# A change to a kernel

A Trainium2 kernel in raw Bass. Each change is traced through the code before it is run; then its result is given, and at the end why.

## The inputs

From the reference program:

~~~python
kernel_name = 'mk_gnn_ffn_d2_gnn_r8_8fb75c'
~~~

The reference program's inputs, by name, type and shape:

~~~text
x: float32 [1250, 512]
src: int32 [20000]
dst: int32 [20000]
edge_weight: float32 [20000]
L0_gnn_eps: float32 []
L0_gnn_W1: float32 [512, 1024]
L0_gnn_b1: float32 [1024]
L0_gnn_g1: float32 [1024]
L0_gnn_be1: float32 [1024]
L0_gnn_W2: float32 [1024, 512]
L0_gnn_b2: float32 [512]
L0_gnn_g2: float32 [512]
L0_gnn_be2: float32 [512]
L0_ffn_gate_w: float32 [1, 512, 8]
L0_ffn_experts: float32 [8, 512, 512]
L1_gnn_weight: float32 [512, 512]
L1_ffn_rw: float32 [7, 512]
L1_ffn_rb: float32 [7]
L1_ffn_w1: float32 [8, 512, 2048]
L1_ffn_b1: float32 [8, 2048]
L1_ffn_w2: float32 [8, 2048, 512]
L1_ffn_b2: float32 [8, 512]
~~~

## The kernel

This version passes the check below. Parts that the changes do not touch are left out, as marked.

~~~python
from contextlib import ExitStack
import numpy as np
import concourse.bass as bass
from concourse import mybir
F32 = mybir.dt.float32
F32R = mybir.dt.float32r
F16 = mybir.dt.float16
BF16 = mybir.dt.bfloat16
I32 = mybir.dt.int32
ACT = mybir.ActivationFunctionType
ALU = mybir.AluOpType
X = mybir.AxisListType.X
N = 1250
D = 512
TR = 125
NT = N // TR
EVEN_ROWS = 112
KD = D // 128
EDGES = 20000
EB = 125
NB = EDGES // EB
EQ = NB // 2
WIN = 32
NW = -(-N // WIN)
NC = NT * 128
ND = NW * WIN
SLOTS = 4
GROUP = NW // NT
KEY = 2048
HID0 = 1024
KH0 = HID0 // 128
NE = 8
TOP = N // NE
PLACES = 160
NP = NE * PLACES
# ... lines 36 to 42 stand in the diff
SINKHORN = 8
BLOCKS = [(0, 418), (418, 834), (834, 1250)]
BW = 418
TBLOCKS = [(0, 418), (418, 836), (836, 1250)]
TBW = 418
SHIFTS = [26, 22, 18, 14, 10, 6, 2, 0]
HIGH = 5
DG_TOP, DG_STEP, DG_FIRST, DG_END = 0, 8, 16, 18
C_ID, C_ONE, C_BLK, C_TRI, C_LSEL, C_LONE, C_ROW = 0, 128, 256, 384, 512, 536, 539
C_I32, C_W2K, C_BLKNO, C_PLACE, C_FIRST, C_MASK, C_FAR, C_I10 = 540, 572, 612, 772, 780, 788, 868, 869
C_Q = C_I10 + NC
C_G = C_Q + 128
C_TOKEN = C_G + NG
C_END = C_TOKEN + 2 * NT
def shape_constants():
    c = np.zeros((128, C_END), np.float32)
    p = np.arange(128)
    c[:, C_ID:C_ID + 128] = np.eye(128)
    c[:, C_ONE:C_ONE + 128] = 1
    c[:, C_BLK:C_BLK + 128] = p[:, None] // 16 == p[None] // 16
    c[:, C_TRI:C_TRI + 128] = p[:, None] <= p[None]
    for depth in range(3):
        for e in range(NE):
            node, bit = 2**depth - 1 + (e >> (3 - depth)), (e >> (2 - depth)) & 1
            c[node, C_LSEL + 8 * depth + e] = 1 if bit else -1
            c[e, C_LONE + depth] = 0 if bit else 1
    c[:, C_ROW] = p
    c[:, C_I32:C_I32 + WIN] = np.arange(WIN)
    c[:, C_W2K:C_W2K + NW] = KEY * np.arange(NW)
    c[:, C_BLKNO:C_BLKNO + NB] = (2 * np.arange(EQ)[None] + np.arange(2)[:, None]).reshape(-1)
    c[:, C_PLACE:C_PLACE + NE] = PLACES * np.arange(NE)
    c[:, C_FIRST:C_FIRST + NE] = p[:, None] == 16 * np.arange(NE)
    c[:, C_MASK:C_MASK + NE * NT] = np.arange(NE * NT) % NT != 0
    c[:, C_FAR] = FAR + p
    i10 = np.full((NT, 128), -1.0)
    i10[:, :TR] = np.arange(N).reshape(NT, TR)
    c[:, C_I10:C_Q] = i10.reshape(-1)
    c[:, C_Q:C_G] = np.arange(128)
    c[:, C_G:C_TOKEN] = np.arange(NG)
    token = TR * np.arange(NT)[None] + p[:, None]
    c[:, C_TOKEN:] = np.stack([token // 128 * 128 - NOBODY, token % 128], 2).reshape(128, 2 * NT)
    digits = np.zeros((128, DG_END), np.float32)
    tried = np.zeros((128, len(SHIFTS) + 1), np.float32)
    for r, s in enumerate(SHIFTS):
        limit = 4 if r == len(SHIFTS) - 1 else 16
        used = p % 16 < limit - 1
        tried[:, r] = np.where(used, (p % 16 + 1) * 2.0**s, 0)
        digits[:, DG_TOP + r] = np.where(used, TOP, 2 * N)
# ... lines 91 to 96 left out
REG = X_AT + NT * D * 4
A1_END = REG + NT * ND * 4
XN_AT = REG + 6 * NT * ND + 2 * NT * D * 4 + 2 * KD * N * 4 + 4096
A0_BYTES = NT * ND * 2
ROWS = NT * D * 4
COLS = KD * N * 4
# ... lines 103 to 115 left out
        self.engine, self.semaphore, self.n = None, semaphore, 0
    def on(self, engine):
        self.engine = engine
        return self
    def mark(self, ins):
        ins.then_inc(self.semaphore, 1)
        self.n += 1
        return self.n
    def wait(self, n=None):
        self.engine.wait_ge(self.semaphore, self.n if n is None else n)
    def then(self, ins):
        n = self.mark(ins)
        self.wait()
        return n
# ... lines 130 to 134 left out
def phase_edges(nc, sem, g):
    room = Room(nc, g.scratch_at)
# ... lines 137 to 184 left out
    with nc.Block() as block:
        @block.sync
        def _(sp):
            for to, of in loads:
                sp.dma_start(to, of).then_inc(loaded, 16)
            sp.dma_start(i10f[:, :], g.consts_d[:, C_I10:C_Q]).then_inc(i10_loaded, 16)
# ... lines 191 to 197 left out
        def _(v):
# ... lines 199 to 207 left out
            s.mark(v.scalar_tensor_tensor(out=keyrem[:, 0, :], in0=win_i[:, :], scalar=float(KEY),
                                          in1=raw_i[:, 0, :], op0=ALU.mult, op1=ALU.add))
# ... lines 210 to 213 left out
            for a in range(4):
                at.spread = s.mark(v.tensor_scalar(spread[:, a, :], g.ones[0:EQ, 0:NW], extent[:, a:a + 1], None,
                                                   ALU.mult))
# ... lines 217 to 228 left out
            s.then(v.tensor_scalar(meets1[:, :], ext[:, 0], g.rowno[0:NW, :], None, ALU.is_le))
            s.then(v.scalar_tensor_tensor(out=meets[:, :], in0=ext[:, 1], scalar=g.rowno[0:NW, :],
                                          in1=meets1[:, :], op0=ALU.is_ge, op1=ALU.mult))
            s.mark(v.scalar_tensor_tensor(out=pick[:, 0, :], in0=meets[:, :], scalar=-256.0,
                                          in1=g.blkno[0:NW, :], op0=ALU.mult, op1=ALU.add))
            s.then(v.tensor_tensor(pick[:, 1, :], meets[:, :], g.blkno[0:NW, :], ALU.mult))
            s.mark(v.tensor_reduce(ends[:, 0:1], pick[:, 0, :], X, ALU.min))
            s.then(v.tensor_reduce(ends[:, 1:2], pick[:, 1, :], X, ALU.max))
            s.mark(v.tensor_scalar(lohi[:, 0:1], ends[:, 0:1], 256.0, float(NB - 1), ALU.add, ALU.min))
# ... lines 238 to 242 left out
            s.then(v.tensor_tensor(d[:, :, 0, :], rem16[:, :, :],
                                   iota16[:, :].unsqueeze(1).to_broadcast(shape), ALU.is_equal))
            s.mark(v.tensor_tensor(d[:, :, 3, :], d[:, :, 0, :], parts[:, :, 2:3].to_broadcast(shape), ALU.mult))
            for c in range(2):
                v.wait_ge(part_spread, c + 1)
                s.mark(v.tensor_tensor(d[:, :, 1 + c, :], d[:, :, 0, :], part16[:, c, :, :], ALU.mult))
# ... lines 249 to 285 left out
def phase_adjacency(nc, sem, g):
    room = Room(nc, g.scratch_at)
    S = room("src_onehot", [EB, SLOTS, NC], BF16)
# ... lines 289 to 312 left out
    with nc.Block() as block:
        @block.vector
        def _(v):
# ... lines 316 to 320 left out
            for w in range(NW):
                i, j = divmod(w, GROUP)
                lo, hi = bounds[j]
                for p in range(PAIRS):
                    v.wait_ge(used, w * PAIRS + p + 1)
                    for u in (2 * p, 2 * p + 1):
                        ins = v.tensor_scalar(S[:, u, :], g.i10[:, :], float(KEY * w),
                                              g.key[:, bass.ds(lo + u, 1)], ALU.add, ALU.is_equal)
                    ins.then_inc(made, 1)
                with v.Fori(lo + SLOTS, hi) as b:
                    v.wait_ge(more_used, v.snap(n))
                    v.tensor_scalar(S_more[:, :], g.i10[:, :], float(KEY * w), g.key[:, bass.ds(b, 1)],
                                    ALU.add, ALU.is_equal).then_inc(more_made, 1)
# ... lines 334 to 418 left out
class NormSteps:
# ... lines 420 to 423 left out
    def step(self, i):
# ... lines 425 to 430 left out
        if 0 <= i - self.LAG < NT:
# ... lines 432 to 435 left out
            v.scalar_tensor_tensor(out=g.shift[:, t:t + 1], in0=g.meanvar[:, t, 0:1], scalar=-1.0,
                                   in1=g.rstd[:, t:t + 1], op0=ALU.mult, op1=ALU.mult).then_inc(self.sems.ready, 1)
# ... lines 438 to 456 left out
def bn_scale_shift(v, s, g, var, dev, n, mean, var_ap, bias, gamma, beta, scale, shift, scratch):
# ... lines 458 to 462 left out
    s.then(v.tensor_tensor(scale, scratch[3], gamma, ALU.mult))
    s.then(v.tensor_tensor(scratch[1], scratch[1], scale, ALU.mult))
def phase_gnn0(nc, sem, g):
# ... lines 466 to 469 left out
    R = g.rows_cut
# ... lines 471 to 473 left out
    W2_first = Room(nc, A1_END + A0_BYTES + 8 * 4096)("W2_cut_first", [128, 2, 2, D], F32R)
    W2_rest = Room(nc, A1_END + A0_BYTES + 2 * ROWS + COLS)("W2_cut_rest", [128, KH0 - 2, 2, D], F32R)
    room = Room(nc, A1_END + 2 * COLS)
# ... lines 477 to 479 left out
    cut = sem("g0_cut")
# ... lines 481 to 524 left out
    with nc.Block() as block:
# ... lines 526 to 539 left out
        def _(q):
# ... lines 541 to 547 left out
            q.tensor_tensor(g.gate_part[:, :, :], by_tile, g.rstd[:, :].unsqueeze(2).to_broadcast(shape),
                            ALU.mult).then_inc(gate_step, 1)
            q.tensor_tensor(g.gate_base[:, :, :], g.shift[:, :].unsqueeze(2).to_broadcast(shape),
                            gate_sum.unsqueeze(1).to_broadcast(shape), ALU.mult).then_inc(gate_step, 1)
# ... lines 552 to 670 left out
        def _(v):
# ... lines 672 to 718 left out
            v.scalar_tensor_tensor(out=g.shift[:, :], in0=g.meanvar[:, :, 0], scalar=-1.0, in1=g.rstd[:, :],
                                   op0=ALU.mult, op1=ALU.mult).then_inc(shifted, 1)
# ... lines 721 to 723 left out
            for t in range(NT):
                v.wait_ge(r_lo, t + 1)
                v.wait_ge(residual, t + 1)
                v.tensor_scalar(g.xn[:, t, :], g.xn[:, t, :], g.eps0[0:TR, :], None, ALU.mult).then_inc(scaled, 1)
# ... lines 728 to 765 left out
        for k in range(KD):
            ins = cut_products(t, out, (g.gthi[:, k, c], g.gtlo[:, k, c]),
                               (g.WThi[:, k, :], g.WTlo[:, k, :]), k == 0, k == KD - 1)
        return ins
    return produce
def turn_groups():
    return [(t, c, min(4, NT - c)) for t in range(NT) for c in range(t, NT, 4)]
TURNS = len(turn_groups())
TURNS_IN_SINKHORN = SINKHORN + 2
assert TURNS == TURNS_IN_SINKHORN + len(SHIFTS)
def turn_bank(i):
    return 2 * (i % 3) if i < TURNS_IN_SINKHORN else 5
def turn_tensor(t, g, turned, moved, i):
    r, c0, n = turn_groups()[i]
    if i >= TURNS_IN_SINKHORN:
        t.wait_ge(moved, 2 * i)
    elif i >= 3:
        t.wait_ge(moved, 2 * (i - 2))
    for j in range(n):
        t.transpose(g.psum[0:TR, turn_bank(i), j * TR:(j + 1) * TR],
                    g.A1T[0:TR, c0 + j, r * TR:(r + 1) * TR], g.ident[0:TR, 0:TR])
        ins = t.transpose(g.psum[0:TR, turn_bank(i) + 1, j * TR:(j + 1) * TR],
                          g.A1T[0:TR, r, (c0 + j) * TR:(c0 + j + 1) * TR], g.ident[0:TR, 0:TR])
    ins.then_inc(turned, 1)
def turn_scalar(a, g, turned, moved, i):
    r, c0, n = turn_groups()[i]
    a.wait_ge(turned, i + 1)
    a.activation(g.A1T[0:TR, r, c0 * TR:(c0 + n) * TR], g.psum[0:TR, turn_bank(i), 0:n * TR],
                 ACT.Copy).then_inc(moved, 1)
    a.wait_ge(moved, 2 * i + 1)
    a.activation(g.A1T[0:TR, c0:c0 + n, r * TR:(r + 1) * TR],
                 g.psum[0:TR, turn_bank(i) + 1, 0:n * TR].rearrange("p (c w) -> p c w", c=n),
                 ACT.Copy).then_inc(moved, 1)
def phase_route(nc, sem, g, produce, rows):
    room = Room(nc, g.route_at)
    gT = g.gT
    P16 = room("plan_sixteen_times", [TR, NT, NE, 16], F32)
    above_c = room("above_candidate", [128, N], F32)
    assert room.next <= g.route_end
    room = Room(nc, g.route_at2)
    gates = room("gates", [TR, NT, NE], F32)
    gate_shift = room("gate_shift", [TR, NT, NE], F32)
    tables = room("place_tables", [128, C_END - C_Q], F32)
    tables16 = room("place_tables_bf16", [128, C_TOKEN - C_Q], BF16)
    hot_place = room("place_onehot", [TR, NT, 128], BF16)
# ... lines 811 to 816 stand in the diff
    plan = room("plan", [TR, NT, NE], F32)
    rank, chosen = (room(name, [TR, NE, NT], F32) for name in ("rank", "chosen"))
    above, equal, active = (room(name, [TR, NE, NT], BF16) for name in ("above", "equal", "active"))
    ident16, ones16, upto16, blk16 = (room(name, [128, 128], BF16) for name in (
        "identity_bf16", "ones_bf16", "upto_bf16", "groups_bf16"))
    step16 = room("digit_steps_bf16", [128, DG_END - DG_STEP], BF16)
    small = Room(nc, g.route_small)
    colsum = small("colsum", [TR, NE], F32)
    rcol = small("rcol", [TR, NE], F32)
    rowsum = small("rowsum", [TR, NT], F32)
    rrow = small("rrow", [TR, NT], F32)
    bits = small("threshold_bits", [128, 1], I32)
    low_bits = small("threshold_low_bits", [128, 1], I32)
    cand = small("candidate_bits", [128, 1], I32)
    count = small("count", [128, 1], F32)
    enough = small("enough", [128, 1], BF16)
    diag = small("threshold_diag", [128, NE], F32)
    need = small("need", [TR, NE], F32)
    place = small("place", [TR, NT], F32)
    is_out = small("is_out", [TR, NT], F32)
    at = Record()
    at.tried = [None] * len(SHIFTS)
    produced = sem("c_produced")
    added = sem("c_added")
    stats = g.norm.next_rows()
    normed = sem("c_normed")
    gated = sem("r_gated")
    copied = sem("r_copied")
    to_sum = sem("r_to_sum")
    moved = sem("r_moved")
    to_count = sem("r_to_count")
    counted = sem("r_counted")
    back = sem("r_back")
    applied = sem("r_applied")
    turned_a = sem("r_turned_a")
    moved_a = sem("r_moved_a")
    tables_in = sem("r_tables_in")
    tables_cut = sem("r_tables_cut")
    w_hi = sem("r_w_hi")
    w_lo = sem("r_w_lo")
    V = g.psum[:, 0:5, 0:2 * TR]
    by_expert = plan[:, :, :].rearrange("p t e -> p e t")
    def flat(ap):
        return ap.rearrange("p e t -> p (e t)")
    def make_bf16(v, s):
        for to, of in ((ident16, g.ident), (ones16, g.ones), (blk16, g.blk16)):
# ... lines 863 to 865 left out
    with nc.Block() as block:
        @block.vector
        def _(v):
            s = g.steps.on(v)
            lo, hi = BLOCKS[0]
            for d in range(KD // 2, KD):
                at.scaled = s.mark(v.tensor_scalar(g.yT[:, d, lo:hi], g.yT[:, d, lo:hi], g.bn.scale[:, d:d + 1],
                                                   g.bn.shift[:, d:d + 1], ALU.mult, ALU.add))
# ... lines 874 to 898 left out
            s.mark(v.tensor_tensor(gates[:, :, :], gates[:, :, :], g.rstd[:, :].unsqueeze(2).to_broadcast(shape),
                                   ALU.mult))
            s.then(v.tensor_tensor(gate_shift[:, :, :], g.shift[:, :].unsqueeze(2).to_broadcast(shape),
                                   g.x_gates[:, NT * NE:(NT + 1) * NE].unsqueeze(1).to_broadcast(shape), ALU.mult))
            s.then(v.tensor_tensor(gates[:, :, :], gates[:, :, :], gate_shift[:, :, :], ALU.add))
            s.then(v.tensor_scalar(plan[:, :, :], gates[:, :, :], FLOOR, None, ALU.max))
            for i in range(SINKHORN):
# ... lines 906 to 909 left out
                s.then(v.tensor_tensor(plan[:, :, :], plan[:, :, :], rcol[:, :].unsqueeze(1).to_broadcast([TR, NT, NE]),
                                       ALU.mult))
                s.then(v.tensor_reduce(rowsum[:, :], plan[:, :, :], X, ALU.add))
                s.then(v.reciprocal(rrow[:, :], rowsum[:, :]))
                s.then(v.tensor_tensor(plan[:, :, :], plan[:, :, :], rrow[:, :].unsqueeze(2).to_broadcast([TR, NT, NE]),
                                       ALU.mult))
# ... lines 916 to 918 left out
            for r, shift in enumerate(SHIFTS):
# ... lines 920 to 930 left out
                v.tensor_scalar(enough[:, :], count[:, :], g.digits[:, DG_TOP + r:DG_TOP + r + 1], float(2**shift),
                                ALU.is_ge, ALU.mult).then_inc(to_count, 1)
# ... lines 933 to 936 left out
            at.threshold = s.mark(v.tensor_scalar(diag[:, :], g.first16[:, :], bits[:, :].bitcast(F32), None, ALU.mult))
            v.wait_ge(back, 1)
            least = g.psum[0:TR, 7, 0:NE].unsqueeze(2).to_broadcast([TR, NE, NT])
            s.mark(v.tensor_tensor(above[:, :, :], by_expert, least, ALU.is_gt))
            at.compared = s.mark(v.tensor_tensor(equal[:, :, :], by_expert, least, ALU.is_equal))
            v.wait_ge(back, 2)
            s.mark(v.tensor_reduce(need[:, :], g.psum[0:TR, 7, 0:NE * NT].rearrange("p (e t) -> p e t", e=NE),
                                   X, ALU.add))
            def running():
                s.then(v.tensor_tensor_scan(flat(rank[:, :, :]), g.not_first_tile[0:TR, :],
                                            g.psum[0:TR, 6, 0:NE * NT], 0.0, ALU.mult, ALU.add))
                s.then(v.tensor_tensor(flat(rank[:, :, :]), flat(rank[:, :, :]), g.psum[0:TR, 5, 0:NE * NT],
                                       ALU.add))
            running()
            s.then(v.tensor_scalar(need[:, :], need[:, :], -1.0, float(TOP), ALU.mult, ALU.add))
            s.then(v.tensor_tensor(rank[:, :, :], rank[:, :, :], need[:, :].unsqueeze(2).to_broadcast([TR, NE, NT]),
                                   ALU.is_le))
            s.then(v.tensor_tensor(rank[:, :, :], rank[:, :, :], equal[:, :, :], ALU.mult))
            s.then(v.tensor_tensor(chosen[:, :, :], above[:, :, :], rank[:, :, :], ALU.add))
            at.active = s.mark(v.scalar_tensor_tensor(out=active[:, :, :], in0=by_expert, scalar=0.5,
                                                      in1=chosen[:, :, :], op0=ALU.is_gt, op1=ALU.mult))
            s.then(v.tensor_reduce(is_out[:, :], chosen[:, :, :].rearrange("p e t -> p t e"), X, ALU.add))
            s.then(v.tensor_scalar(is_out[:, :], is_out[:, :], 1.0, None, ALU.add))
            s.then(v.reciprocal(is_out[:, :], is_out[:, :]))
            v.wait_ge(back, 3)
            running()
            s.then(v.tensor_tensor(rank[:, :, :], rank[:, :, :],
                                   g.place0[0:TR, :].unsqueeze(2).to_broadcast([TR, NE, NT]), ALU.add))
            s.then(v.tensor_tensor(rank[:, :, :], rank[:, :, :], active[:, :, :], ALU.mult))
            s.then(v.tensor_reduce(place[:, :], rank[:, :, :].rearrange("p e t -> p t e"), X, ALU.max))
            s.then(v.tensor_scalar(place_i[:, :], place[:, :], -1.0, None, ALU.add))
            s.mark(v.tensor_single_scalar(digits_i[:, 0, :], place_i[:, :], 127, ALU.bitwise_and))
            s.then(v.tensor_single_scalar(digits_i[:, 1, :], place_i[:, :], 7, ALU.logical_shift_right))
            s.then(v.tensor_copy(digits[:, :, :], digits_i[:, :, :]))
            v.wait_ge(tables_cut, 1)
            s.then(v.tensor_tensor(hot_group[:, :, :], digits[:, 1, :].unsqueeze(2).to_broadcast([TR, NT, NG]),
                                   tables16[0:TR, C_G - C_Q:C_TOKEN - C_Q].unsqueeze(1).to_broadcast([TR, NT, NG]),
                                   ALU.is_equal))
            numbers = tables[0:TR, C_TOKEN - C_Q:].rearrange("p (t a) -> p t a", a=2)
            s.mark(v.tensor_tensor(token_part[:, :, :, :], hot_group[:, :, :].unsqueeze(3).to_broadcast([TR, NT, NG, 2]),
                                   numbers.unsqueeze(2).to_broadcast([TR, NT, NG, 2]), ALU.mult))
            at.hot = s.mark(v.tensor_tensor(hot_place[:, :, :], digits[:, 0, :].unsqueeze(2).to_broadcast([TR, NT, 128]),
                                            tables16[0:TR, 0:128].unsqueeze(1).to_broadcast([TR, NT, 128]),
                                            ALU.is_equal))
            s.mark(v.scalar_tensor_tensor(out=g.share[:, :], in0=place[:, :], scalar=1.0, in1=is_out[:, :],
                                          op0=ALU.min, op1=ALU.mult))
            v.wait_ge(back, 4)
# ... lines 984 to 990 stand in the diff
                b, d = divmod(j, KD)
                lo, hi = BLOCKS[b]
                ins = t.matmul(g.psum[0:NE, 4 + b, 0:hi - lo], g.gate[:, d, :], g.yT[:, d, lo:hi],
                               start=d == 0, stop=d == KD - 1)
                if d == KD - 1:
                    ins.then_inc(gated, 1)
            def gate_turn(b):
                t.wait_ge(copied, b + 1)
                for i in ((0, 1, 2), (3, 4, 5), (6, 7, 8, 9))[b]:
                    ins = t.transpose(g.psum[0:TR, 7, i * NE:(i + 1) * NE], gT[:, i * TR:(i + 1) * TR],
                                      g.ident[0:NE, 0:NE])
                return ins
            for i in range(NT):
                if i == 0:
                    t.wait_ge(g.steps.semaphore, at.applied)
                    t.wait_ge(applied, 2)
                elif i in (3, 6):
                    t.wait_ge(applied, 2 + KD * (i // 3))
                if i >= 4:
                    t.wait_ge(added, i - 3)
                produce(t, i, g.psum[0:TR, i % 4, :]).then_inc(produced, 1)
                if 3 <= i < 9:
                    gate_part(2 * i - 6)
                    gate_part(2 * i - 5)
            gate_turn(0)
            gate_turn(1)
            gate_turn(2).then_inc(moved, 1)
            t.wait_ge(added, NT)
            turn_tensor(t, g, turned_a, moved_a, 0)
            for i in range(SINKHORN):
                t.wait_ge(to_sum, i + 1)
                t.matmul(g.psum[0:TR, 6, 0:NE], g.ones[0:TR, 0:TR], colsum[:, :], start=True,
                         stop=True).then_inc(moved, 1)
                turn_tensor(t, g, turned_a, moved_a, 1 + i)
            turn_tensor(t, g, turned_a, moved_a, 1 + SINKHORN)
            t.wait_ge(g.steps.semaphore, at.steps_made)
            for c in range(2):
                t.matmul(g.psum[:, 7, 16 + c:17 + c], ident16[:, :],
                         step16[:, DG_FIRST - DG_STEP + c:DG_FIRST - DG_STEP + c + 1], start=c == 0, stop=False,
                         skip_group_check=True)
            t.wait_ge(g.steps.semaphore, at.planned)
            t.wait_ge(moved_a, 2 * TURNS_IN_SINKHORN)
            for i in range(NT):
                ins = t.transpose(g.psum[:, i // 2, i % 2 * TR:(i % 2 + 1) * TR],
                                  P16[:, i, :, :].rearrange("p e c -> p (e c)"), g.ident[0:TR, 0:TR])
# ... lines 1036 to 1058 left out
            for i in range(NT):
                ins = t.matmul(g.psum[:, 0, 0:2 * NG], hot_place[:, i, :],
                               token_part[:, i, :, :].rearrange("p g a -> p (g a)"), start=i == 0, stop=i == NT - 1)
            ins.then_inc(back, 1)
        @block.scalar
        def _(a):
            def apply(b, d):
                lo, hi = BLOCKS[b]
                a.activation(g.yT[:, d, lo:hi], g.yT[:, d, lo:hi], ACT.Relu, bias=g.bn.shift[:, d:d + 1],
                             scale=g.bn.scale[:, d:d + 1]).then_inc(applied, 1)
            def cut_w(e, k):
                a.wait_ge(g.w_loaded[e], 16)
                a.activation((g.ewhi0, g.ewhi1)[e][:, k, :], g.eraw[:, e, k, :], ACT.Copy).then_inc(w_hi, 1)
            for d in range(KD // 2):
                apply(0, d)
            for d in range(KD):
                apply(1, d)
            for i in range(NT + 2):
                j = i - 2
                if i < NT:
                    deviation(a, g, stats, i)
                if i in (1, 2):
                    apply(2, 2 * i - 2)
                    apply(2, 2 * i - 1)
                if 0 <= j < NT:
                    a.wait_ge(stats.ready, stats.after(j))
                    norm_rows(a, g, rows, j).then_inc(normed, 1)
                if i in (3, 5, 7):
                    b = (i - 3) // 2
                    lo, hi = BLOCKS[b]
                    a.wait_ge(gated, b + 1)
                    a.activation(gT[:, lo:hi], g.psum[0:NE, 4 + b, 0:hi - lo], ACT.Copy).then_inc(copied, 1)
            for i in range(TURNS):
                turn_scalar(a, g, turned_a, moved_a, i)
                if i < 2 * KD:
                    cut_w(i // KD, i % KD)
        @block.gpsimd
        def _(q):
            q.wait_ge(tables_in, 16)
            q.tensor_copy(tables16[:, :], tables[:, 0:C_TOKEN - C_Q]).then_inc(tables_cut, 1)
        @block.sync
        def _(sp):
            for e in range(2):
                sp.dma_start(g.eraw[:, e], g.experts[e].rearrange("(k p) d -> p k d", p=128)).then_inc(
                    g.w_loaded[e], 16)
            sp.dma_start(tables[:, :], g.consts_d[:, C_Q:C_END]).then_inc(tables_in, 16)
# ... lines 1105 to 1110 stand in the diff
                    g.w_loaded[e], 16)
class Gather1:
    RING = 3
    def __init__(self, sem, g):
        self.g = g
        self.hi_cut = sem("g1_hi")
        self.lo_cut = sem("g1_lo")
        self.used = sem("g1_used")
        self.summed = sem("g1_summed")
        self.t_hi = sem("g1_thi")
        self.t_lo = sem("g1_tlo")
        self.order = [(b, k) for b in range(3) for k in range(NT)]
    def scalar_chunk(self, a, i):
        g, (b, k) = self.g, self.order[i]
        lo, hi = BLOCKS[b]
        if i >= self.RING:
            a.wait_ge(self.used, i - self.RING + 1)
        a.activation(g.a1hi[:, i % self.RING, 0:hi - lo], g.A1T[0:TR, k, lo:hi], ACT.Copy).then_inc(self.hi_cut, 1)
    def scalar_drain(self, a, b):
        g, (lo, hi) = self.g, BLOCKS[b]
        a.wait_ge(self.summed, b + 1)
        for d in range(KD):
            a.activation(g.gthi[:, d, lo:hi], g.psum[:, b % 2 * 4 + d, 0:hi - lo], ACT.Copy).then_inc(self.t_hi, 1)
    def scalar_rest(self, a):
        for i in range(NT, 3 * NT):
            if i % NT == 2:
                self.scalar_drain(a, i // NT - 1)
            self.scalar_chunk(a, i)
        self.scalar_drain(a, 2)
    def vector_chunk(self, v, i):
        g, (b, k) = self.g, self.order[i]
        lo, hi = BLOCKS[b]
        v.wait_ge(self.hi_cut, i + 1)
        v.tensor_tensor(g.a1lo[:, i % self.RING, 0:hi - lo], g.A1T[0:TR, k, lo:hi],
                        g.a1hi[:, i % self.RING, 0:hi - lo].bitcast(F32), ALU.subtract).then_inc(self.lo_cut, 1)
    def vector_drain(self, v, b):
        g, (lo, hi) = self.g, BLOCKS[b]
        for d in range(KD):
            v.wait_ge(self.t_hi, b * KD + d + 1)
            v.tensor_tensor(g.gtlo[:, d, lo:hi], g.psum[:, b % 2 * 4 + d, 0:hi - lo],
                            g.gthi[:, d, lo:hi].bitcast(F32), ALU.subtract).then_inc(self.t_lo, 1)
    def vector_rest(self, v):
        for i in range(NT, 3 * NT):
            if i % NT == 3:
                self.vector_drain(v, i // NT - 1)
            self.vector_chunk(v, i)
        self.vector_drain(v, 2)
    def tensor(self, t, rows_cut):
        g = self.g
        for i, (b, k) in enumerate(self.order):
            lo, hi = BLOCKS[b]
            if b == 0:
                t.wait_ge(rows_cut, k + 1)
            if k == 0 and b == 2:
                t.wait_ge(self.t_lo, KD)
            t.wait_ge(self.lo_cut, i + 1)
            for d in range(KD):
                f = slice(d * 128, (d + 1) * 128)
                ins = cut_products(t, g.psum[:, b % 2 * 4 + d, 0:hi - lo], (g.r1hi[:, k, f], g.r1lo[:, k, f]),
                                   (g.a1hi[:, i % self.RING, 0:hi - lo], g.a1lo[:, i % self.RING, 0:hi - lo]),
                                   k == 0, k == NT - 1)
            ins.then_inc(self.used, 1)
            if k == NT - 1:
                t.matmul(g.psum[:, b % 2 * 4 + 3, 0:2], g.zeros[:, :], g.zeros[:, 0:2], start=False,
                         stop=True, skip_group_check=True).then_inc(self.summed, 1)
def phase_experts(nc, sem, g):
    turned = sem("x_turned")
    x_hi = sem("x_hi")
    x_lo = sem("x_lo")
    w_hi = sem("x_whi")
    w_lo = sem("x_wlo")
    summed = sem("x_summed")
    copied = sem("x_copied")
    stored = [sem("x_stored0"), sem("x_stored1"), sem("x_stored2"), sem("x_stored3")]
    fetched = [sem(f"x_fetched{i}") for i in range(NT // 2)]
    back = [sem(f"x_back{i}") for i in range(NG // 2 + 1)]
    owners_out = sem("x_owners_out")
    owners_in = sem("x_owners_in")
    added = sem("x_added")
    stats = g.norm.next_rows()
    normed = sem("x_normed")
    r_hi = sem("x_rhi")
    r_lo = sem("x_rlo")
    w2_in = sem("x_w")
    wt = sem("x_wt")
    wt_hi = sem("x_wt_hi")
    wt_lo = sem("x_wt_lo")
    gather = Gather1(sem, g)
    def arrival(i):
        return i if i < 2 else 1 + i // 2
    def cut_buffers(e):
        return (g.ewhi0, g.ewlo0) if e % 2 == 0 else (g.ewhi1, g.ewlo1)
# ... lines 1203 to 1209 stand in the diff
                                     bounds_check=N - 1, oob_is_err=False).then_inc(back[arrival(i)], 16)
            for i in range(NG // 2 + 1):
                q.wait_ge(back[i], 16 if i < 2 else 32)
            q.wait_ge(owners_in, 16)
            for c in range(2 * NE):
# ... lines 1215 to 1221 stand in the diff
                         allow_slow_non_contiguous=True).then_inc(owners_out, 16)
            sp.wait_ge(owners_out, 16)
            sp.dma_start(g.owner_by_chunk[:, :], g.owner_d.rearrange("(c p) a -> p (c a)", p=CH),
                         allow_slow_non_contiguous=True).then_inc(owners_in, 16)
            for c in range(2 * NE):
                if c % 2 == 0 and 4 <= c // 2 + 3 < NE:
                    e = c // 2 + 3
                    sp.wait_ge(w_lo, e - 3)
                    sp.dma_start(g.eraw[:, e % 2], g.experts[e].rearrange("(k p) d -> p k d", p=128)).then_inc(
                        g.w_loaded[e % 2], 16)
                if c == NG:
                    sp.wait_ge(x_lo, NG)
# ... lines 1234 to 1240 stand in the diff
                                 token_rows[lo:hi, t:t + 2, :]).then_inc(fetched[t // 2], 16)
        @block.scalar
        def _(a):
            def cut_w(e):
                a.wait_ge(g.w_loaded[e % 2], 16 * (e // 2 + 1))
                a.wait_ge(summed, 2 * (e - 1))
                a.activation(cut_buffers(e)[0][:, :, :], g.eraw[:, e % 2], ACT.Copy).then_inc(w_hi, 1)
            def cut_x(i):
                a.wait_ge(turned, i + 1)
                a.activation(g.gxhi[:, :, i * 128:(i + 1) * 128],
                             g.psum[:, i % 4, :].rearrange("p (k c) -> p k c", k=KD), ACT.Copy).then_inc(x_hi, 1)
            cut_x(0)
            cut_x(1)
            for e in range(NE):
                if 1 <= e < NE - 1:
                    cut_w(e + 1)
                for h in range(2):
                    c = 2 * e + h
                    a.wait_ge(summed, c + 1)
                    if c >= 4:
                        a.wait_ge(stored[c % 4], 16 * (c // 4))
                    a.activation(g.y_rows[:, c % 4, :], g.psum[0:CH, 4 + c % 4, :], ACT.Copy).then_inc(copied, 1)
                    if c + 2 < NG:
                        cut_x(c + 2)
            for k in range(KD):
                a.wait_ge(wt, k + 1)
                a.activation(g.WThi[:, k, :], g.psum[:, k, :], ACT.Copy).then_inc(wt_hi, 1)
            for t in range(NT + 2):
                if t >= 2:
                    a.wait_ge(stats.ready, stats.after(t - 2))
                    norm_rows(a, g, g.xn1, t - 2).then_inc(normed, 1)
                    a.wait_ge(normed, t - 1)
                    a.activation(g.r1hi[:, t - 2, :], g.xn1[:, t - 2, :], ACT.Copy).then_inc(r_hi, 1)
                    gather.scalar_chunk(a, t - 2)
                if t < NT:
                    deviation(a, g, stats, t)
            gather.scalar_rest(a)
        @block.vector
        def _(v):
            def cut_w(e):
                hi, lo = cut_buffers(e)
                v.wait_ge(w_hi, e - 1)
                v.tensor_tensor(lo[:, :, :], g.eraw[:, e % 2], hi[:, :, :].bitcast(F32),
                                ALU.subtract).then_inc(w_lo, 1)
            s = g.steps.on(v)
# ... lines 1286 to 1292 left out
            for e in range(NE):
                if 1 <= e < NE - 1:
                    cut_w(e + 1)
                for i in (2 * e + 2, 2 * e + 3):
                    if i < NG:
# ... lines 1298 to 1303 left out
            for t in range(NT + 3):
                if t < NT:
                    v.wait_ge(fetched[t // 2], 32)
                    v.scalar_tensor_tensor(out=g.x_rows[:, t, :], in0=g.fetched_rows[:, t, :],
                                           scalar=g.share[:, t:t + 1], in1=g.x_rows[:, t, :],
                                           op0=ALU.mult, op1=ALU.add).then_inc(added, 1)
# ... lines 1310 to 1318 left out
        def _(t):
# ... lines 1320 to 1329 left out
            for e in range(NE):
# ... lines 1331 to 1333 left out
                for h in range(2):
# ... lines 1335 to 1344 left out
                    if c + 2 < NG:
# ... lines 1346 to 1360 left out
def tree_buffers(nc, g, low, middle, high):
    room = Room(nc, low)
    xf_at = room.next
    g.xf = room("f_xT", [128, KD, NPAD], F32)
    over = Room(nc, xf_at)
    g.w2hi = over("w2_hi", [128, 2, 2, D], F32R)
    g.w2lo = over("w2_lo", [128, 2, 2, D], F32R)
    g.b2b = over("b2_by_token", [128, 2, D], F32)
    room.next = max(room.next, over.next)
# ... lines 1370 to 1381 left out
    room = Room(nc, middle)
# ... lines 1383 to 1385 left out
    g.hhi = room("hidden_hi", [128, 4, N], F32R)
    hidden_at = room.next
    g.hlo = room("hidden_lo", [128, 4, N], F32R)
    g.hid = Room(nc, hidden_at)("hidden", [128, 4, N], F32)
    g.middle_end = room.next
    room = Room(nc, high)
    g.raw1 = room("w1_raw", [128, KD, 256], F32)
    raw2_at = room.next
    g.raw2 = room("w2_raw", [128, 2, D], F32)
# ... lines 1395 to 1400 left out
    g.node_z = room("node_z", [7, N], F32)
# ... lines 1402 to 1405 left out
def phase_tree(nc, sem, g, produce, rows):
# ... lines 1407 to 1450 left out
    PRODUCTS = counts("D B1 C1 A1 A2 E B2 A3 B3 A4 F B4 A5 B5 C2 A6")
# ... lines 1452 to 1515 left out
    with nc.Block() as block:
# ... lines 1517 to 1552 left out
        def _(q):
# ... lines 1554 to 1589 left out
            q.tensor_tensor(g.pairs[:, :, :].rearrange("p t (n b) -> p t n b", n=2),
                            g.branch[:, :, :, 0:1].to_broadcast([TR, NT, 2, 2]), by_node[:, :, 1:3, :],
                            ALU.mult).then_inc(leaf_step, 1)
            q.wait_ge(leaf_step, 1)
            q.tensor_tensor(g.leaf[:, :, :].rearrange("p t (n b) -> p t n b", n=4),
                            g.pairs[:, :, :].unsqueeze(3).to_broadcast([TR, NT, 4, 2]), by_node[:, :, 3:7, :],
                            ALU.mult).then_inc(leaf_made, 1)
# ... lines 1597 to 1599 left out
        def _(a):
# ... lines 1601 to 1699 left out
            for G in range(1, GROUPS):
                copy(G, "P6", "D", 0, 1, BX)
# ... lines 1702 to 1890 left out
        def _(v):
# ... lines 1892 to 1959 left out
            def add_b2(Q):
# ... lines 1961 to 1966 left out
                for i in B2_TILES[Q % 4]:
# ... lines 1968 to 1971 left out
                    v.scalar_tensor_tensor(out=g.x_rows[:, i, :], in0=g.b2b[0:TR, e % 2, :],
                                           scalar=g.leaf[:, i, e:e + 1], in1=g.x_rows[:, i, :],
                                           op0=ALU.mult, op1=ALU.add).then_inc(b2_added, 1)
            def add_y(Q, i):
# ... lines 1976 to 1981 left out
                v.scalar_tensor_tensor(out=g.x_rows[:, i, :], in0=g.psum[0:TR, i % Y_BANKS, :],
                                       scalar=g.leaf[:, i, e:e + 1], in1=g.x_rows[:, i, :],
                                       op0=ALU.mult, op1=ALU.add).then_inc(y_added, 1)
# ... lines 1985 to 1991 left out
            def less_both(to, a, b):
                v.scalar_tensor_tensor(out=to, in0=a, scalar=-1.0, in1=b, op0=ALU.mult,
# ... lines 1994 to 2002 left out
            v.memset(g.xf[:, :, N:NPAD], 0.0).then_inc(x_pad, 1)
# ... lines 2004 to 2141 left out
def gnn_ffn_kernel(nc, x, src, dst, edge_weight, gnn0_eps, gnn0_W1, gnn0_b1, gnn0_g1, gnn0_be1, gnn0_W2,
                   gnn0_b2, gnn0_g2, gnn0_be2, gate_w, experts, gnn1_weight, rw, rb, w1, b1, w2, b2,
                   consts_d, bits_d, out):
    with ExitStack() as ctx:
# ... lines 2146 to 2165 left out
        g.rowno = g.small[:, C_ROW:C_ROW + 1]
# ... lines 2167 to 2189 left out
        g.token_of = keep("token_of_place", [128, NG], I32)
        g.owner_of = keep("owner_of_place", [128, NG], I32)
# ... lines 2192 to 2205 left out
        bn.d = keep("bn_rdev", [128, KH0], F32)
        bn.scale = keep("bn_scale", [128, KH0], F32)
        bn.shift = keep("bn_shift", [128, KH0], F32)
        g.route_small = keep.next
        assert keep.next + 32 * 20 <= X_AT, keep.next
        g.x_rows = Room(nc, X_AT)("x_rows", [TR, NT, D], F32)
        room = Room(nc, REG)
        g.A1T = room("A1T", [128, NT, ND], F32)
        g.A0T = room("A0T", [128, NT, ND], BF16)
        g.D_all = room("dst_onehot", [EB, NB + SLOTS, 4, WIN], BF16)
        g.D_flat = g.D_all[:, :, :, :].rearrange("p b a w -> p (b a w)")
        g.i10 = room("i10", [EB, NC], F16)
        g.scratch_at = room.next
        g.xn = Room(nc, XN_AT)("xn", [TR, NT, D], F32)
        phase_edges(nc, sem, g)
        phase_adjacency(nc, sem, g)
        room = Room(nc, A1_END + A0_BYTES)
        g.rows_cut = room("xn_hi_lo", [TR, NT, 2, D], F32R)
        g.thi = room("hT_hi", [128, KD, N], F32R)
        g.tlo = room("hT_lo", [128, KD, N], F32R)
        g.a0chunk = room("A0_chunk", [TR, 2, BW], F32R)
        g.gate_part = room("gate_part", [TR, NT, NE], F32)
        assert room.next <= XN_AT
        g.h1 = Room(nc, A1_END)("h1", [128, KH0, N], F32)
        g.y_at = A1_END + A0_BYTES + 2 * ROWS
        g.yT = Room(nc, g.y_at)("yT", [128, KD, N], F32)
        g.W2_raw = Room(nc, XN_AT + 4096)("W2_raw", [128, KH0, D], F32)
        phase_gnn0(nc, sem, g)
        room = Room(nc, A1_END)
        g.eraw = room("expert_raw", [128, 2, KD, D], F32)
        g.ewhi0 = room("expert_hi0", [128, KD, D], F32R)
        g.ewlo0 = room("expert_lo0", [128, KD, D], F32R)
        places_at = room.next
        g.c_rows = room("c_rows", [TR, NT, D], F32)
        g.route_at, g.route_end, g.route_at2 = room.next, g.y_at, g.y_at
        assert room.next <= g.y_at
        room = Room(nc, g.y_at + COLS)
        g.gT = room("gates_T", [NE, N], F32)
        room = Room(nc, places_at)
        g.g_rows = room("rows_by_place", [128, NG, D], F32)
        fetched_at = room.next
        g.gxhi = room("xT_by_place_hi", [128, KD, NP], F32R)
        g.gxlo = room("xT_by_place_lo", [128, KD, NP], F32R)
        g.ewhi1 = room("expert_hi1", [128, KD, D], F32R)
        g.ewlo1 = room("expert_lo1", [128, KD, D], F32R)
# ... lines 2251 to 2257 stand in the diff
        phase_route(nc, sem, g, turn_y(g), g.c_rows)
        room = Room(nc, A1_END)
        g.xn1 = Room(nc, room.next)("d_rows", [TR, NT, D], F32)
        room.next += ROWS
        rows_end = room.next
        g.WThi = room("WT_hi", [128, KD, D], F32R)
        g.WTlo = room("WT_lo", [128, KD, D], F32R)
        g.gthi = room("aggT_hi", [128, KD, N], F32R)
        g.gtlo = room("aggT_lo", [128, KD, N], F32R)
        assert room.next >= fetched_at + ROWS
        g.r1hi = room("d_rows_hi", [TR, NT, D], F32R)
        f_rows_at = room.next - ROWS
        g.r1lo = room("d_rows_lo", [TR, NT, D], F32R)
        g.a1hi = room("A1_hi", [TR, 3, BW], F32R)
        g.a1lo = room("A1_lo", [TR, 3, BW], F32R)
        g.W_rows = Room(nc, places_at + KD * D * 4)("W_rows", [128, KD, D], F32)
        phase_experts(nc, sem, g)
        tree_buffers(nc, g, REG, rows_end, f_rows_at + ROWS)
        assert g.low_end <= rows_end and g.middle_end <= f_rows_at + ROWS
        f_rows = Room(nc, f_rows_at)("f_rows", [TR, NT, D], F32)
        phase_tree(nc, sem, g, project(g), f_rows)
def kernel(**inputs):
    import concourse.bacc as bacc
    from concourse.bass_utils import run_bass_kernel_spmd
    nc = bacc.Bacc("TRN2", target_bir_lowering=False, num_devices=1)
    names = {
        "gnn0_eps": "L0_gnn_eps", "gnn0_W1": "L0_gnn_W1", "gnn0_b1": "L0_gnn_b1", "gnn0_g1": "L0_gnn_g1",
        "gnn0_be1": "L0_gnn_be1", "gnn0_W2": "L0_gnn_W2", "gnn0_b2": "L0_gnn_b2", "gnn0_g2": "L0_gnn_g2",
        "gnn0_be2": "L0_gnn_be2", "gate_w": "L0_ffn_gate_w", "experts": "L0_ffn_experts",
        "gnn1_weight": "L1_gnn_weight", "rw": "L1_ffn_rw", "rb": "L1_ffn_rb", "w1": "L1_ffn_w1",
        "b1": "L1_ffn_b1", "w2": "L1_ffn_w2", "b2": "L1_ffn_b2",
    }
    consts, bits = shape_constants()
    arrays, drams = {}, {}
    for name in INPUTS:
        a = {"consts_d": consts, "bits_d": bits}.get(name)
        if a is None:
            a = np.ascontiguousarray(inputs[names.get(name, name)])
            a = a.reshape(1) if a.ndim == 0 else a
        arrays["in_" + name] = a
        drams[name] = nc.dram_tensor("in_" + name, a.shape, mybir.dt.from_np(a.dtype), kind="ExternalInput").ap()
    drams["out"] = nc.dram_tensor("out_rows", (N, D), F32, kind="ExternalOutput").ap()
    gnn_ffn_kernel(nc, **drams)
    got = run_bass_kernel_spmd(nc, [arrays], core_ids=[0])
    return got.results[0]["out_rows"]
~~~

## The check

Each version is built for the chip and then run in the instruction-level simulator with its race detector on. The run must end, and the outputs must be finite and agree with the reference within bounds. A version can fail by a data race, a semaphore race, a deadlock, NaN or inf, wrong values, a read of memory that it has not written, or a refusal by the build. The simulator fills memory that was never written with NaN and refuses most reads of bytes that still belong to an earlier tile.

## Change 1, to the kernel above

~~~diff
--- before.py
+++ after.py
@@ -36,7 +36,7 @@
 CH = PLACES // 2
 NG = NP // 128
 FAR = 3000
-NOBODY = 2048
+NOBODY = NG * 128
 HID1 = 2048
 EPS = 1e-5
 FLOOR = 1e-10
@@ -811,6 +811,8 @@
     hot_group = room("group_onehot", [TR, NT, NG], BF16)
     token_part = room("token_by_group", [TR, NT, NG, 2], BF16)
     token = room("token_of_place_f32", [128, NG], F32)
+    spare = room("spare_row", [128, NG], F32)
+    vacant = room("vacant", [128, NG], F32)
     place_i = room("place_i", [TR, NT], I32)
     digits_i = room("place_digits_i", [TR, 2, NT], I32)
     digits = room("place_digits", [TR, 2, NT], BF16)
@@ -984,7 +986,11 @@
             s.then(v.tensor_reduce(token[:, :], g.psum[:, 0, 0:2 * NG].rearrange("p (g a) -> p g a", a=2),
                                    X, ALU.add))
             s.mark(v.tensor_scalar(g.token_of[:, :], token[:, :], float(NOBODY), float(N - 1), ALU.add, ALU.min))
-            s.mark(v.tensor_scalar(g.owner_of[:, :], token[:, :], float(NOBODY), None, ALU.add))
+            s.mark(v.tensor_scalar(spare[:, :], tables[:, C_G - C_Q:C_TOKEN - C_Q], 128.0, g.rowno[:, :], ALU.mult, ALU.add))
+            s.then(v.tensor_scalar(vacant[:, :], token[:, :], 0.0, None, ALU.is_equal))
+            s.then(v.tensor_tensor(spare[:, :], spare[:, :], vacant[:, :], ALU.mult))
+            s.mark(v.scalar_tensor_tensor(out=g.owner_of[:, :], in0=token[:, :], scalar=float(NOBODY), in1=spare[:, :],
+                                          op0=ALU.add, op1=ALU.add))
         @block.tensor
         def _(t):
             def gate_part(j):
@@ -1105,6 +1111,8 @@
             for t in range(NT):
                 sp.wait_ge(normed, t + 1)
                 sp.dma_start(g.c_d[t * TR:(t + 1) * TR, :], g.c_rows[:, t, :]).then_inc(g.c_stored, 16)
+            sp.dma_start(g.c_d[N:2 * N, :].rearrange("(t p) d -> p t d", p=TR), g.c_rows[:, :, :]).then_inc(g.c_stored, 16)
+            sp.dma_start(g.c_d[2 * N:NOBODY + NP, :], g.c_rows[0:NOBODY + NP - 2 * N, 0, :]).then_inc(g.c_stored, 16)
             for e in range(2):
                 sp.wait_ge(w_lo, len(SHIFTS) * (e + 1))
                 sp.dma_start(g.eraw[:, e], g.experts[e + 2].rearrange("(k p) d -> p k d", p=128)).then_inc(
@@ -1203,7 +1211,7 @@
     with nc.Block() as block:
         @block.gpsimd
         def _(q):
-            q.wait_ge(g.c_stored, 16 * NT)
+            q.wait_ge(g.c_stored, 16 * (NT + 2))
             for i in range(NG):
                 q.indirect_dma_start(g.g_rows[:, i, :], None, g.c_d[:, :],
                                      bass.IndirectOffsetOnAxis(ap=g.token_of[:, i:i + 1], axis=0),
@@ -1215,7 +1223,7 @@
                 q.wait_ge(copied, c + 1)
                 q.indirect_dma_start(g.c_d[:, :], bass.IndirectOffsetOnAxis(ap=g.owner_by_chunk[:, c:c + 1], axis=0),
                                      g.y_rows[:, c % 4, :], None,
-                                     bounds_check=N - 1, oob_is_err=False).then_inc(stored[c % 4], 16)
+                                     bounds_check=NOBODY + NP - 1, oob_is_err=False).then_inc(stored[c % 4], 16)
         @block.sync
         def _(sp):
             sp.dma_start(g.owner_d.rearrange("(g p) a -> p (g a)", p=128), g.owner_of[:, :],
@@ -1234,7 +1242,7 @@
                     sp.dma_start(g.W_rows[:, :, :], g.gnn1_weight.rearrange("(o p) d -> p o d", p=128)).then_inc(w2_in, 16)
             for i in range(4):
                 sp.wait_ge(stored[i], 16 * 4)
-            token_rows = g.c_d.rearrange("(t p) d -> p t d", p=TR)
+            token_rows = g.c_d[0:N, :].rearrange("(t p) d -> p t d", p=TR)
             for t in range(0, NT, 2):
                 for lo, hi in ((0, EVEN_ROWS), (EVEN_ROWS, TR)):
                     sp.dma_start(g.fetched_rows[lo:hi, t:t + 2, :],
@@ -2251,7 +2259,7 @@
         g.route_at2 = room.next
         g.y_rows = room("expert_results", [CH, 4, D], F32)
         g.fetched_rows = Room(nc, fetched_at)("fetched_rows", [TR, NT, D], F32)
-        g.c_d = nc.dram_tensor("c_rows_d", (N, D), F32).ap()
+        g.c_d = nc.dram_tensor("c_rows_d", (NOBODY + NP, D), F32).ap()
         g.owner_d = nc.dram_tensor("owner_of_place_d", (NP, 1), I32).ap()
         g.w_loaded = [sem("expert_loaded0"), sem("expert_loaded1")]
         g.c_stored = sem("c_stored")
~~~

### Trace

**Step 1. The hunks in order.**
- `NOBODY`: 2048 becomes `NG * 128` = 10*128 = 1280.
- `phase_route` gains `spare` and `vacant`, both [128, 10] F32, in the `route_at2` room after `token`.
- The end of the vector stream: `owner_of` now comes from four instructions.
- The sync stream of `phase_route`: two more DMAs from `c_rows` to `c_d`, each adding 16 to `c_stored`.
- The gpsimd wait: 16*10 becomes 16*12.
- The scatter's `bounds_check`: 1249 becomes 2559.
- `token_rows` takes `c_d[0:N, :]`.
- `c_d` grows from 1250 to 1280+1280 = 2560 rows.

**Step 2. Does 1280 keep the token encoding exact?** The table stores `token // 128 * 128 - NOBODY` and `token % 128`. The first part runs from -1280 for token 0 to 1152-1280 = -128 for token 1249. These are multiples of 128 with a factor of at most 10, and the second part is at most 127, so BF16 `token_part` holds both exactly. The `hot_place` matmul picks one token per place, and its FP32 result reduces to token-1280, from -1280 to -31. A place without a token gives 0. No occupied place reaches 0, since that would need token 1280. `is_equal` with 0.0 therefore separates the two cases.

**Step 3. The values of the indices.**
- `token_of` = min(token+1280, 1249). Token 0 gives 0, token 1249 gives 1249, and a vacant place gives min(1280, 1249) = 1249. The gather stays within `bounds_check=N - 1`, as it did with 2048.
- `spare` = 128*g + p from `tables[:, C_G - C_Q:C_TOKEN - C_Q]`, which is columns 128 to 137, shape [128, 10]. These hold `np.arange(NG)` on all 128 partitions. `rowno` is column `C_ROW`, set to p. Place (g=0, p=0) gives 0, (5, 64) gives 704, and (9, 127) gives 1279.
- `owner_of` = token + 1280 + spare*vacant. An occupied place gives its token, 0 to 1249. A vacant place gives 1280 + place, 1280 to 2559.

`owner_d` is written with `(g p) a -> p (g a)`, so its row is g*128+p, the same number as `spare`. Every vacant row is distinct and lies above every token row. The Trainium skill's DMA page says indices must be unique within one DMA, because a repeated row keeps one writer's data. That holds within each 80-place chunk and across chunks, because a token has one place in `place[:, :]`, a maximum over experts.

A token with no place gives `place_i` = -1. The logical shift right by 7 yields a huge group number that matches none of 0 to 9, so the token enters no sum.

**Step 4. Ordering of the new vector instructions.** `token` is written under `s.then`, so it is complete before anything follows. `token_of` and the first `spare` are only marked, and neither reads the other. `vacant` goes through `s.then`, whose wait is for the current `self.n`, and that count includes the `spare` mark. The in-place multiply then reads finished `spare` and `vacant` and is itself a `then`. The last instruction reads finished `spare` and `token`. Could the reads of `tables` race with its DMA? The stream has already executed `v.wait_ge(tables_cut, 1)`, and that increment follows gpsimd's `q.wait_ge(tables_in, 16)`. This access is ordered.

Are the forms legal? A constant plus a per-partition pointer already appears in `v.tensor_scalar(S[:, u, :], g.i10[:, :], float(KEY * w), g.key[...], ALU.add, ALU.is_equal)`. Operands start at partition 0 and lie in SBUF, so no quadrants differ. The FP32 to I32 output has the same type as the old one, and the values are whole numbers under 2560. The definition of `g.small` is not printed, but its use through `rowno` is.

The extra marks raise `s.n` after every recorded `at.` value of this block, so the tensor engine's recorded thresholds stay as they were.

**Step 5. Space and neighbours.** The two tiles add 80 bytes before padding. `route_at2` is A1_END + 32768 + 20480 + 40960 + 16384 = A1_END + 110592. The tiles in this room come to roughly 7.4 KiB, while `y_rows` starts at the same address and takes 8192 bytes in the passing code. The end stays near A1_END + 118100, below `y_rows`' end at A1_END + 118784. `W2_raw` reaches REG + 182336 against about REG + 169300 here, so capacity is not an issue. No live buffer after this room is visible in the lines 2251 to 2257.

**Step 6. The two new DMAs.** The first writes rows 1250 to 2499. `(t p) d -> p t d` with p=125 gives [125, 10, 512], the shape of `c_rows`. The second writes rows 2500 to 2559: 60 rows against `c_rows[0:60, 0, :]`, both [60, 512]. Together with the ten per-tile stores, all 2560 rows are written before the gather names `c_d[:, :]`.

Are the sources ready? The loop's last trip waits `normed` >= 10 on the same sync stream, before either DMA is issued, so all ten tiles are normalised. The destinations are disjoint from rows 0 to 1249, so completion order among these DMAs does not matter.

**Step 7. Who may overwrite `c_rows` or read `c_d` too early?** `g_rows` starts at `places_at`, as `c_rows` does, and both are 20480 bytes. Its writers are the gathers, behind `q.wait_ge(g.c_stored, 16 * (NT + 2))` = 192. Twelve DMAs give exactly 192, so the threshold means that all have landed, and no partial count is used. `gxhi` begins after `g_rows`. `W_rows` overlaps that area but waits for `x_lo` >= NG, after the gathers were consumed. No other wait on `c_stored` is printed.

**Step 8. The scatter against the rest.** The first trip, c=0, waits `copied` >= 1. A middle trip, c=8, uses slot 0. The last, c=15, uses slot 3. Gathers finished earlier through `back[...]`, 16, 16, then 32 for each pair, so gather reads and scatter writes of `c_d` are separate. The rows initialised by the new DMAs were complete at 192, before a scatter could rewrite 1280 to 2559. Scatters in flight together name disjoint rows. Vacant places carry finite products of row 1249 and land in rows that nobody fetches.

**Step 9. The final fetch.** `c_d[0:N, :]` rearranged with p=125 gives ten tiles, as before; without the slice 2560 would not divide by 125. Each `stored[i]` gets four scatters, 64, matching `16 * 4`. Unplaced tokens keep their stored row, multiplied by a share of 0.

**Step 10. Weighing.** No fault was found. The riskiest new access is the write of vacant places into real DRAM rows. It is closed by `spare` giving 1280 + place, all distinct and within `bounds_check=NOBODY + NP - 1`, and by the wait for 192 ahead of the gathers. The remaining doubt lies in unprinted lines around the rooms and `c_stored`. The forecast is that this version passes.

Verdict before the run: it passes the check (chance of passing: 91 in 100).

### Result

The version passed the check. It also gave the right result on a Trainium2 chip.

## Why change 1 passed

A near version failed with a data race:

~~~text
RaceCondition: Single-core race (core 0)
WRITE(c_rows_d) without proper synchronization with prior op WRITE(c_rows_d) that updates x_stored0 to 16, but this WRITE only waited on x_stored0 >= 0. Both are SDMA packets (numbered per (queue, engine) ring, over the whole run, in the order their producers registered them): prior is packets on SWDGE queue 0 (qPoolDynamic) engines 12,13,14,15 (#10 on engine 0); current is packets on SWDGE queue 0 (qPoolDynamic) engines 0,1,2,3,4,5,6,7,8,9,10,11,12,13,14,15 (#11 on engine 0): the two DMAs spray these bytes over their engines differently (or the simulator does not know which engine moves which [cut]
[cut]
~~~

From that version to this one (the hunks that bear on the fault; 4 others are left out):

~~~diff
--- before.py
+++ after.py
@@ -985,5 +987,9 @@
                                    X, ALU.add))
             s.mark(v.tensor_scalar(g.token_of[:, :], token[:, :], float(NOBODY), float(N - 1), ALU.add, ALU.min))
-            s.mark(v.tensor_scalar(g.owner_of[:, :], token[:, :], float(NOBODY), None, ALU.add))
+            s.mark(v.tensor_scalar(spare[:, :], tables[:, C_G - C_Q:C_TOKEN - C_Q], 128.0, g.rowno[:, :], ALU.mult, ALU.add))
+            s.then(v.tensor_scalar(vacant[:, :], token[:, :], 0.0, None, ALU.is_equal))
+            s.then(v.tensor_tensor(spare[:, :], spare[:, :], vacant[:, :], ALU.mult))
+            s.mark(v.scalar_tensor_tensor(out=g.owner_of[:, :], in0=token[:, :], scalar=float(NOBODY), in1=spare[:, :],
+                                          op0=ALU.add, op1=ALU.add))
         @block.tensor
         def _(t):
@@ -1216,5 +1224,5 @@
                 q.indirect_dma_start(g.c_d[:, :], bass.IndirectOffsetOnAxis(ap=g.owner_by_chunk[:, c:c + 1], axis=0),
                                      g.y_rows[:, c % 4, :], None,
-                                     bounds_check=NOBODY, oob_is_err=False).then_inc(stored[c % 4], 16)
+                                     bounds_check=NOBODY + NP - 1, oob_is_err=False).then_inc(stored[c % 4], 16)
         @block.sync
         def _(sp):
@@ -2252,5 +2260,5 @@
         g.y_rows = room("expert_results", [CH, 4, D], F32)
         g.fetched_rows = Room(nc, fetched_at)("fetched_rows", [TR, NT, D], F32)
-        g.c_d = nc.dram_tensor("c_rows_d", (NOBODY + 1, D), F32).ap()
+        g.c_d = nc.dram_tensor("c_rows_d", (NOBODY + NP, D), F32).ap()
         g.owner_d = nc.dram_tensor("owner_of_place_d", (NP, 1), I32).ap()
         g.w_loaded = [sem("expert_loaded0"), sem("expert_loaded1")]
~~~

The easiest place to break is the scatter `q.indirect_dma_start(g.c_d[:, :], ...)`. Each trip waits for `copied`, and no printed gpsimd wait makes scatter 1 wait for scatter 0. The scalar wait on `stored[c % 4]` starts only at c = 4, to reuse a `y_rows` slot. Consecutive scatters may therefore be in flight together, and only disjoint destination rows keep them safe. The DMA page supplies the rule: nothing orders DMAs across the engines, and only a completion semaphore does.

The near version gave every vacant place `token + NOBODY` = 0 + 2048. With `bounds_check=NOBODY` and `c_d` of `NOBODY + 1` rows, row 2048 was a real row, shared by all vacant places. The message reports two unordered writes of `c_rows_d`, the prior one updating `x_stored0` to 16 and the current one having waited only for `x_stored0 >= 0`. That is likely scatter 0 (packets #10) against scatter 1 (#11); the trips are not named.

Here `owner_of` adds `spare` times `vacant`, so vacant place k goes to row 1280 + k, from 1280 to 2559. Tokens keep rows 0 to 1249, one place each. `bounds_check=NOBODY + NP - 1` = 2559 and a `c_d` of 2560 rows admit all of these. No two scatters share a row.

The trace in hindsight. The forecast was right, and for the right cause. Steps 3 and 8 decided it: distinct rows 1280 + place for vacant places, and "Scatters in flight together name disjoint rows". Recounted: 128*9 + 127 = 1279, so the last vacant row is 2559; the gather threshold is 16*12 = 192; each `stored` semaphore gets 4*16 = 64; the last store covers 60 rows. Step 5 rested partly on left-out lines about the rooms and on unseen padding, and step 4 on the unprinted definition of `g.small`. The pass settles the room and operand doubts as far as the checker goes, and the stated chip run separately gave the right result.

To carry over. When padding entries of a scatter are moved from dropped indices to real rows, check that every entry of all scatters that may be in flight together names its own row, because the in-bounds dummy row becomes a shared write target.
